# Reordering of the attention-to-expert transition: per-engine schedules, row scatters, early tile loads and the second rank product

A Trainium2 kernel in raw Bass, reviewed for correctness before it was run.

## The reference

~~~python
import numpy as np
import jax
import jax.numpy as jnp
def _softmax(x, axis=-1):
    return jax.nn.softmax(x, axis=axis)
def _gelu(x):
    return jax.nn.gelu(x, approximate=True)
def _silu(x):
    return jax.nn.silu(x)
def _sigmoid(x):
    return jax.nn.sigmoid(x)
def _layernorm(x, axis=-1, eps=1e-05):
    m = jnp.mean(x, axis=axis, keepdims=True)
    v = jnp.var(x, axis=axis, keepdims=True)
    return (x - m) / jnp.sqrt(v + eps)
def _scatter_add(tgt, idx, src, axis=0):
    return tgt.at[idx].add(src)
def _segment_sum(src, seg, n):
    return jax.ops.segment_sum(src, seg, n)
kernel_name = 'mk_flamingo_gated_d1_seqx_r4_a90fb8'
def setup_inputs(seed: int=0):
    np.random.seed(seed)
    _w = jnp.asarray
    def _rec_inputs():
        import jax
        import jax.numpy as jnp
        _rk = jax.random.key(seed)
        x = -0.0002928 + 1 * jax.random.normal(jax.random.fold_in(_rk, 1), (2, 1024, 256), jnp.float32)
        _lenS = 1024 - jax.random.randint(jax.random.fold_in(_rk, 7), (2,), 0, max(1, 1024 // 4) + 1, jnp.int32)
        _lenS2 = 77 - jax.random.randint(jax.random.fold_in(_rk, 8), (2,), 0, max(1, 77 // 4) + 1, jnp.int32)
        _ctx_1024P = jax.random.normal(jax.random.fold_in(_rk, 11), (2, 16, 256), jnp.float32)
        _ctx_1024c = jax.random.dirichlet(jax.random.fold_in(_rk, 511), 0.3 * jnp.ones((16,), jnp.float32), (2, 77))
        _ctx_1024t = jnp.einsum('bsk,bkd->bsd', _ctx_1024c, _ctx_1024P)
        _ctx_1024t = _ctx_1024t * jax.lax.rsqrt(jnp.mean(jnp.square(_ctx_1024t)) + 1e-12) * 0.953939
        ctx_1024 = -1.39393e-06 + 0.999914 * (_ctx_1024t + 0.3 * jax.random.normal(jax.random.fold_in(_rk, 611), (2, 77, 256), jnp.float32))
        _g = jax.random.normal(jax.random.fold_in(_rk, 9001), (2, 1), jnp.float32)
        _g = jnp.sign(_g) * jnp.maximum(jnp.abs(_g), 1.0) + (_g == 0) * 1.0
        g_xattn = _g[0]
        g_ffn = _g[1]
        return (x, ctx_1024, g_xattn, g_ffn)
    x, ctx_1024, g_xattn, g_ffn = _rec_inputs()
    def _L0_xattn_setup():
        import jax, jax.numpy as jnp
        import numpy as np
        D_MODEL = 256
        NUM_HEADS = 16
        HEAD_DIM = D_MODEL // NUM_HEADS
        B, S = (2, 512)
        def _split_heads(x):
            b, s, _ = x.shape
            return x.reshape(b, s, NUM_HEADS, HEAD_DIM).transpose(0, 2, 1, 3)
        key = jax.random.key(seed)
        ks = jax.random.split(key, 11)
        scale = 1.0 / np.sqrt(D_MODEL)
        inp = {'Q': jax.random.normal(ks[0], (B, S, D_MODEL), jnp.float32), 'K': jax.random.normal(ks[1], (B, S, D_MODEL), jnp.float32), 'V': jax.random.normal(ks[2], (B, S, D_MODEL), jnp.float32), 'Wq': jax.random.normal(ks[3], (D_MODEL, D_MODEL), jnp.float32) * scale, 'bq': jax.random.normal(ks[4], (D_MODEL,), jnp.float32) * scale, 'Wk': jax.random.normal(ks[5], (D_MODEL, D_MODEL), jnp.float32) * scale, 'bk': jax.random.normal(ks[6], (D_MODEL,), jnp.float32) * scale, 'Wv': jax.random.normal(ks[7], (D_MODEL, D_MODEL), jnp.float32) * scale, 'bv': jax.random.normal(ks[8], (D_MODEL,), jnp.float32) * scale, 'Wo': jax.random.normal(ks[9], (D_MODEL, D_MODEL), jnp.float32) * scale, 'bo': jax.random.normal(ks[10], (D_MODEL,), jnp.float32) * scale}
        return inp
    _L0_xattn_all = _L0_xattn_setup()
    _L0_xattn_in = {k: v for k, v in _L0_xattn_all.items() if k in ('Wq', 'bq', 'Wk', 'bk', 'Wv', 'bv', 'Wo', 'bo')}
    del _L0_xattn_all
    def _L0_ffn_setup():
        import jax, jax.numpy as jnp
        import numpy as np
        E = 8
        TOP_K = 2
        D = 256
        H = 2 * D
        key = jax.random.key(seed)
        k0, k1, k2, k3, k4 = jax.random.split(key, 5)
        scale = 0.02
        x = jax.random.normal(k0, (4, 512, D), dtype=jnp.float32)
        Wg = jax.random.normal(k1, (D, E), dtype=jnp.float32) * scale
        W1 = jax.random.normal(k2, (E, D, H), dtype=jnp.float32) * scale
        W2 = jax.random.normal(k3, (E, D, H), dtype=jnp.float32) * scale
        W3 = jax.random.normal(k4, (E, H, D), dtype=jnp.float32) * scale
        return {'x': x, 'Wg': Wg, 'W1': W1, 'W2': W2, 'W3': W3}
    _L0_ffn_all = _L0_ffn_setup()
    _L0_ffn_in = {k: v for k, v in _L0_ffn_all.items() if k in ('Wg', 'W1', 'W2', 'W3')}
    del _L0_ffn_all
    return {'x': x, 'ctx_1024': ctx_1024, 'g_xattn': g_xattn, 'g_ffn': g_ffn, 'L0_xattn_Wq': _L0_xattn_in['Wq'], 'L0_xattn_bq': _L0_xattn_in['bq'], 'L0_xattn_Wk': _L0_xattn_in['Wk'], 'L0_xattn_bk': _L0_xattn_in['bk'], 'L0_xattn_Wv': _L0_xattn_in['Wv'], 'L0_xattn_bv': _L0_xattn_in['bv'], 'L0_xattn_Wo': _L0_xattn_in['Wo'], 'L0_xattn_bo': _L0_xattn_in['bo'], 'L0_ffn_Wg': _L0_ffn_in['Wg'], 'L0_ffn_W1': _L0_ffn_in['W1'], 'L0_ffn_W2': _L0_ffn_in['W2'], 'L0_ffn_W3': _L0_ffn_in['W3']}
def reference(x, ctx_1024, g_xattn, g_ffn, L0_xattn_Wq, L0_xattn_bq, L0_xattn_Wk, L0_xattn_bk, L0_xattn_Wv, L0_xattn_bv, L0_xattn_Wo, L0_xattn_bo, L0_ffn_Wg, L0_ffn_W1, L0_ffn_W2, L0_ffn_W3):
    import jax
    import jax.numpy as jnp
    def _L0_xattn_ref(Q, K, V, Wq, bq, Wk, bk, Wv, bv, Wo, bo):
        import jax, jax.numpy as jnp
        import numpy as np
        D_MODEL = 256
        NUM_HEADS = 16
        HEAD_DIM = D_MODEL // NUM_HEADS
        B, S = (2, 512)
        def _split_heads(x):
            b, s, _ = x.shape
            return x.reshape(b, s, NUM_HEADS, HEAD_DIM).transpose(0, 2, 1, 3)
        q = _split_heads(Q @ Wq + bq)
        k = _split_heads(K @ Wk + bk)
        v = _split_heads(V @ Wv + bv)
        scores = jnp.einsum('bhqd,bhkd->bhqk', q, k) / jnp.sqrt(jnp.asarray(HEAD_DIM, q.dtype))
        attn = jax.nn.softmax(scores, axis=-1)
        out = jnp.einsum('bhqk,bhkd->bhqd', attn, v)
        out = out.transpose(0, 2, 1, 3).reshape(Q.shape[0], -1, D_MODEL)
        return out @ Wo + bo
    def _L0_ffn_ref(x, Wg, W1, W2, W3):
        import jax, jax.numpy as jnp
        import numpy as np
        E = 8
        TOP_K = 2
        D = 256
        H = 2 * D
        logits = jnp.einsum('bsd,de->bse', x, Wg)
        top_vals, top_idx = jax.lax.top_k(logits, TOP_K)
        probs = jax.nn.softmax(top_vals, axis=-1)
        onehot = jax.nn.one_hot(top_idx, E, dtype=x.dtype)
        weights = jnp.einsum('bsk,bske->bse', probs, onehot)
        out = jnp.zeros_like(x)
        for e in range(E):
            u = jnp.einsum('bsd,dh->bsh', x, W1[e])
            v = jnp.einsum('bsd,dh->bsh', x, W2[e])
            h = u * jax.nn.sigmoid(u) * v
            y = jnp.einsum('bsh,hd->bsd', h, W3[e])
            out = out + y * weights[..., e][..., None]
        return out
    x = x + jnp.tanh(g_xattn[0]) * _L0_xattn_ref(_layernorm(x, axis=-1), ctx_1024, ctx_1024, L0_xattn_Wq, L0_xattn_bq, L0_xattn_Wk, L0_xattn_bk, L0_xattn_Wv, L0_xattn_bv, L0_xattn_Wo, L0_xattn_bo)
    x = x + jnp.tanh(g_ffn[0]) * _L0_ffn_ref(_layernorm(x, axis=-1), L0_ffn_Wg, L0_ffn_W1, L0_ffn_W2, L0_ffn_W3)
    return x
_drawn_inputs = setup_inputs
def setup_inputs(seed=0):
    import zlib
    import numpy as np
    out = dict(_drawn_inputs(seed))
    spreads = {}
    factors = {'L0_xattn_bq': 5.116,
     'L0_xattn_bk': 8.0,
     'L0_ffn_Wg': 4.428,
     'L0_ffn_W1': 3.89,
     'L0_ffn_W2': 3.84,
     'L0_ffn_W3': 3.845}
    for name, (base, spread) in spreads.items():
        noise = np.random.default_rng([zlib.crc32(name.encode()), seed]).standard_normal(out[name].shape)
        drawn = base * np.exp(spread * noise) if base else spread * noise
        out[name] = jnp.asarray(drawn.astype(out[name].dtype))
    for name, factor in factors.items():
        out[name] = (out[name] * factor).astype(out[name].dtype)
    return out
~~~

## The kernel before

This version passed the check below.

Parts that the change does not touch are left out, as marked.

~~~python
from contextlib import ExitStack
import concourse.bass as bass
from concourse import mybir
P = 128
ALU = mybir.AluOpType
ACT = mybir.ActivationFunctionType
AX_X = mybir.AxisListType.X
F32 = mybir.dt.float32
BF16 = mybir.dt.bfloat16
I32 = mybir.dt.int32
U32 = mybir.dt.uint32
F32R = mybir.dt.float32r
def middle(t, low, high):
    return low <= t < high if isinstance(t, int) else True
def run_steps(eng, step, first, last):
    with eng.Fori(first // 2, last // 2) as i:
        for parity in range(2):
            step(i * 2 + parity, parity, i)
def flamingo_layer(nc, x, ctx, g_xattn, g_ffn, wq, bq, wk, bk, wv, bv, wo, bo, wg, w1, w2, w3, out):
    B, S, D = x.shape
    KEYS = ctx.shape[1]
    HD = 16
    HEADS = D // HD
    E, _, HID = w1.shape
    DK = D // P
    HK = HID // P
    T = B * S
    TT = T // P
    HEADS_HALF = P // HD
    FLAT = HEADS * KEYS
    PCH = -(-FLAT // P)
    VW = HD + 1
    BANK_HEADS = 6
    TOPK = 2
    SQ = 1.0 / float(HD) ** 0.5
    EPS = 1e-5
    META = 4
    ROW = D + META
    CAPACITY = T + P
    XS_ROWS = E * CAPACITY + P
    NT = T * TOPK // P + E - 1
    GROUPS = ((0, TT // 2), (TT // 2, TT))
    NG = len(GROUPS)
    NGT = max(b - a for a, b in GROUPS)
    READY = [-(-(b * P * TOPK - E * (P - 1)) // P) for _, b in GROUPS[:-1]] + [NT]
    COLS = max(b - a for a, b in zip([0] + READY, READY))
    LOOP_A = (6, 12)
    LOOP_E = ((NT - 1 - (NT - 1 - 16) // 2 * 2, NT - 1),)
    SCHEDULE = ([("A", t) for t in range(LOOP_A[0])] + [("loop A",) + LOOP_A, ("top", 0, 0), ("top", 0, 1), ("A", 12),
                 ("weights", 0), ("A", 13), ("slots", 0), ("A", 14), ("A", 15), ("tables", 0), ("A", 16),
                 ("A", 17), ("E", 0), ("A", 18), ("E", 1), ("A", 19), ("top", 1, 0), ("top", 1, 1), ("E", 2),
                 ("ranks", 1), ("slots", 1), ("E", 3), ("weights", 1), ("E", 4), ("tables", 1), ("E", 5)]
                + [("E", j) for j in range(6, LOOP_E[0][0])] + [("loop E",) + r for r in LOOP_E]
                + [("E", NT - 1), ("E", NT)])
    SPLIT = (2, 2 + 2 * E)
    PIECE = 512
    PIECES = 3 * DK * HID // PIECE
    RANK_STEP = 12
    assert HID == PIECE and PIECES == 6 and HK * D == 2 * PIECE
    assert B == 2 and S % P == 0 and DK == 2 and HEADS == 16 and TT % 2 == 0 and NT % 2 == 1
    head0 = [c * P // KEYS for c in range(PCH)]
    heads_in = [min(c * P + P - 1, FLAT - 1) // KEYS - head0[c] + 1 for c in range(PCH)]
    SPAN = max(heads_in)
    xs = nc.dram_tensor("sorted_rows", (XS_ROWS, ROW), F32).ap()
    acc = nc.dram_tensor("accumulator", (T + P, D), F32).ap()
    vflat_dram = nc.dram_tensor("values_by_head", (B, PCH * P, VW), F32).ap()
    with ExitStack() as stack:
        def sb(name, shape, dt=F32):
            return stack.enter_context(nc.sbuf_tensor(name, shape, dt))
        def sem(name):
            return stack.enter_context(nc.semaphore(name))
        bank = [stack.enter_context(nc.psum_tensor(f"bank{i}", [P, 512], F32)) for i in range(6)]
        score_banks = stack.enter_context(nc.psum_tensor("score_banks", [P, 2, 512], F32))
        ident = sb("ident", [P, P])
        ones_f = sb("ones_f", [P, P])
        before_b = sb("before_b", [P, P], BF16)
# ... lines 77 to 96 left out
        wl_sb = low_area[:, 0:E * low_words].bitcast(BF16).rearrange("p (e c n) -> p e c n", e=E, c=PIECES)
        w_piece = sb("w_piece", [P, 3, PIECE])
        pad_rows = w_piece[:, 0, 0:ROW]
        xTh = sb("xTh", [P, DK, P], F32R)
        hTh = sb("hTh", [P, HK, P], F32R)
        setup_at = [(E - 1) * low_words]
        def setup_buffer(words, partitions=P):
# ... lines 104 to 115 left out
        rows = sb("rows", [P, TT, ROW])
        x_sb = x1 = rows[:, :, 0:D]
        mv1 = sb("mv1", [P, TT, 2])
        var1 = sb("var1", [P, TT])
# ... lines 120 to 166 left out
        NV = NG * E
# ... lines 168 to 276 left out
        N_POOL_SETUP = [0]
# ... lines 278 to 295 left out
        def _(pool):
# ... lines 297 to 325 left out
            pool.iota(desc_i, pattern=[[-1, E]], base=E, channel_multiplier=0).then_inc(pool_step, 1)
            pool.iota(cap_base_i, pattern=[[CAPACITY, E]], base=0, channel_multiplier=0).then_inc(pool_step, 1)
            pool.iota(tile_no_i, pattern=[[1, NT]], base=0, channel_multiplier=0).then_inc(pool_step, 1)
            pool.iota(tile_128_i, pattern=[[P, TT]], base=0, channel_multiplier=0).then_inc(pool_step, 1)
# ... lines 330 to 358 left out
            def residual(t):
                pool.tensor_tensor(x1[:, t, :], x_sb[:, t, :], bo_sb[:, :], ALU.add).then_inc(residual_ready, 1)
            def normalise_x1(t):
                p = t % 2
# ... lines 363 to 369 left out
                if t >= 1:
                    pool.wait_ge(probsT_in_psum, chunk_groups(t + 2, 2))
                pool.tensor_scalar(xg[:, :], x1[:, t, :], rstd2[:, p:p + 1], shift2[:, p:p + 1],
                                   ALU.mult, ALU.add).then_inc(xg_ready, 1)
            def keep_rows(t):
                p = t % 2
                pool.wait_ge(acc_written, 16 * (t + 1))
                pool.tensor_scalar(rows[:, t, 0:D], x1[:, t, :], rstd2[:, p:p + 1], shift2[:, p:p + 1],
                                   ALU.mult, ALU.add).then_inc(rows_kept, 1)
            def scatter(t):
                for c in range(TOPK):
                    pool.indirect_dma_start(
                        out=xs, out_offset=bass.IndirectOffsetOnAxis(ap=slot[c][:, t:t + 1].bitcast(U32), axis=0),
                        in_=rows[:, t, :], in_offset=None).then_inc(rows_scattered[0 if t < GROUPS[0][1] else 1], 16)
            def add_rows(j):
                pool.wait_ge(y_ready, j + 1)
                if j >= 1:
                    pool.wait_ge(y_added, j * 16)
                pool.indirect_dma_start(
                    out=acc, out_offset=bass.IndirectOffsetOnAxis(ap=ids[:, j:j + 1].bitcast(U32), axis=0),
                    in_=y_sb[j % 2], in_offset=None, compute_op=ALU.add).then_inc(y_added, 16)
            def load_high(e):
                if e >= 1:
                    pool.wait_ge(w_high_loaded, 16 * 3 * e)
                for w, at in ((w1[e], 0), (w2[e], 2), (w3[e], 4)):
                    pool.dma_start(wh_sb[:, e, at:at + 2, :].rearrange("p c n -> p (c n)").rearrange(
                        "p (k n) -> p k n", n=w.shape[1]), w.rearrange("(k p) n -> p k n", p=P)).then_inc(w_high_loaded, 16)
            def split_low(t):
                e, at = (t - SPLIT[0]) // 2, t % 2 * 3 + 2
                pool.wait_ge(w_high_loaded, 16 * 3 * (e + 1))
                pool.wait_ge(w_piece_loaded[2], (t - SPLIT[0] + 1) * 16)
                pool.tensor_tensor(wl_sb[:, e, at, :], w_piece[:, 2, :], wh_sb[:, e, at, :].bitcast(F32),
                                   ALU.subtract).then_inc(w_low_ready[2], 1)
            pool.wait_ge(stats1_ready, 1)
            scale_x(0, B)
            normalise_x(0)
            load_high(0)
            normalise_x(1)
            pool.wait_ge(stats1_ready, 2)
            scale_x(B, TT)
            pool.wait_ge(bo_loaded, 16)
            pool.wait_ge(tanh_ready, 1)
            pool.tensor_scalar(bo_sb[:, :], bo_sb[:, :], tg[:, 0:1], 0.0, ALU.mult, ALU.add).then_inc(residual_ready, 1)
            pool.wait_ge(residual_ready, 1)
            residual(0)
            to_scatter = []
            for what, *at in SCHEDULE:
                if what == "loop A":
                    steps = range(*at)
                elif what in ("A", "E"):
                    steps = at[:1]
                elif what == "loop E":
                    steps = range(*at)
                else:
                    steps = ()
                for t in steps:
                    if what in ("A", "loop A"):
                        if t == SPLIT[1]:
                            pool.wait_ge(w_low_ready[0], SPLIT[1] - SPLIT[0])
                            pool.memset(pad_rows, 0.0).then_inc(pad_ready, 1)
                            pool.wait_ge(pad_ready, 1)
                            pool.iota(pad_rows[:, D:D + 1].bitcast(I32), pattern=[[0, 1]], base=T,
                                      channel_multiplier=1).then_inc(pad_ready, 1)
                        if t + 1 < TT:
                            residual(t + 1)
                        if 3 <= t < TT + 3:
                            normalise_x1(t - 3)
                        if 4 <= t < TT + 4:
                            keep_rows(t - 4)
                        if t + 2 < TT:
                            normalise_x(t + 2)
                        if SPLIT[0] <= t < SPLIT[1]:
                            split_low(t)
                        if t % 2 == 1 and (t + 1) // 2 < E:
                            load_high((t + 1) // 2)
                    elif t >= 1:
                        if t == 1:
                            pool.wait_ge(acc_written, 16 * (TT + 1))
                        add_rows(t - 1)
                    if to_scatter:
                        n = 3
                        for u in to_scatter[:n]:
                            scatter(u)
                        del to_scatter[:n]
                if (what, *at) in (("slots", 0), ("weights", 1)):
                    g = at[0]
                    pool.wait_ge(slots_ready, 2 * g + 2)
                    pool.wait_ge(rows_kept, GROUPS[g][1])
                    to_scatter += range(*GROUPS[g])
            assert not to_scatter
        @block.sync
        def _(sp):
            sp.dma_start(ctx_sb[:, :, :], ctx.rearrange("b k d -> k b d")).then_inc(ctx_loaded, 16)
            for w, dst in ((wk, wk_sb), (wv, wv_sb)):
                sp.dma_start(dst[:, :, :], w.rearrange("(k p) n -> p k n", p=P)).then_inc(kv_weights_loaded, 16)
            x_rows = x.rearrange("b s d -> (b s) d")
            for b in range(B):
                sp.dma_start(tiles_of(x_sb, b)[:, 0:1, :], token_view(x_rows, b)[:, 0:1, :]).then_inc(x_first_loaded, 16)
            sp.dma_start(wq_sb, wq.rearrange("(k p) n -> p k n", p=P)).then_inc(wq_loaded, 16)
            for b in range(B):
                sp.dma_start(tiles_of(x_sb, b)[:, 1:, :], token_view(x_rows, b)[:, 1:, :]).then_inc(x_loaded, 16)
            for w, dst in ((wo, wo_sb), (wg, wg_sb[:, :, :])):
                sp.dma_start(dst, w.rearrange("(k p) n -> p k n", p=P)).then_inc(wo_loaded, 16)
            sp.wait_ge(v_ready, B + 1)
            for b in range(B):
                sp.dma_start(vflat_dram[b, 0:FLAT, :].rearrange("(h k) w -> k h w", h=HEADS),
                             v_sb[:, b, :, :]).then_inc(v_stored, 16)
            sp.wait_ge(v_stored, 16 * B)
            sp.wait_ge(vflat_cleared, 1)
            full = FLAT // P
            for b in range(B):
                sp.dma_start(vflat[:, b, 0:full, :],
                             vflat_dram[b, 0:full * P, :].rearrange("(c p) w -> p c w", p=P)).then_inc(vflat_loaded, 16)
                sp.dma_start(vflat[0:FLAT - full * P, b, full, :],
                             vflat_dram[b, full * P:FLAT, :]).then_inc(vflat_loaded, 16)
            for step in range(SPLIT[0], TT + 3):
                t = step - 3
                if t >= 0:
                    sp.wait_ge(x1_ready, t + 1)
                    if t >= 1:
                        sp.wait_ge(acc_written, 16 * t)
                    row = t % B * S + t // B * P
                    sp.dma_start(acc[row:row + P, :], x1[:, t, :]).then_inc(acc_written, 16)
                if step < SPLIT[1]:
                    e, half = (step - SPLIT[0]) // 2, step % 2
                    for k in range(3):
                        n = (step - SPLIT[0]) * 3 + k
                        if n >= 3:
                            sp.wait_ge(w_low_ready[k], n // 3)
                        w, c = (w1, w2, w3)[(half * 3 + k) // 2], (half * 3 + k) % 2
                        rows_of = DK * P // 2 * (1 if w is not w3 else HK // DK)
                        sp.dma_start(w_piece[:, k, :].rearrange("p (k n) -> p k n", n=w.shape[2]),
                                     w[e, c * rows_of:(c + 1) * rows_of, :].rearrange("(k p) n -> p k n", p=P)
                                     ).then_inc(w_piece_loaded[k], 16)
            sp.wait_ge(pad_ready, 2)
            sp.wait_ge(acc_written, 16 * TT)
            sp.dma_start(acc[T:T + P, :], pad_rows[:, 0:D]).then_inc(acc_written, 16)
            sp.dma_start(xs[E * CAPACITY:XS_ROWS, :], pad_rows).then_inc(padding_written, 16)
            def load(j, parity, pair=None):
                if not isinstance(j, int) or j >= 2:
                    sp.wait_ge(xT_in_psum, j - 1)
                    sp.wait_ge(meta_ready, j - 1)
                row = sp.value_load(tile_row_i[0:1, bass.ds(j, 1)], min_val=0, max_val=XS_ROWS - P)
                sp.dma_start(xt[:, parity, :], xs[bass.ds(row, P), :]).then_inc(tile_loaded[parity], 16)
            sp.wait_ge(tables_ready, 1)
            sp.wait_ge(rows_scattered[0], 16 * TOPK * (GROUPS[0][1] - GROUPS[0][0]))
            sp.wait_ge(probsT_in_psum, 3 * TT)
            for j in range(READY[0]):
                load(j, j % 2)
            sp.wait_ge(tables_ready, 2)
            for e in range(E):
                n = sp.value_load(counts_i[0:1, e:e + 1], min_val=0, max_val=T)
                sp.dma_start(xs[bass.ds(n + e * CAPACITY, P), :], pad_rows).then_inc(padding_written, 16)
            sp.wait_ge(padding_written, 16 * (E + 1))
            sp.wait_ge(rows_scattered[1], 16 * TOPK * (GROUPS[1][1] - GROUPS[1][0]))
            first = READY[0] + READY[0] % 2
            for j in range(READY[0], first):
                load(j, j % 2)
            run_steps(sp, load, first, NT - 1)
            load(NT - 1, (NT - 1) % 2)
            sp.wait_ge(y_added, 16 * NT)
            sp.dma_start(out.rearrange("b s d -> (b s) d"), acc[0:T, :]).then_inc(out_written, 16)
            sp.wait_ge(out_written, 16)
        @block.scalar
        def _(act):
            act.dma_start(bk_sb[:, :], bk.rearrange("(k p) -> p k", p=P), allow_slow_non_contiguous=True).then_inc(bk_loaded, 16)
# ... lines 536 to 550 left out
            def attention_step(t, parity, pair):
# ... lines 552 to 557 left out
                for g in range(3):
                    of_probs = middle(t, 1, TT + 1)
                    if of_probs or (g == 2 and middle(t, 3, TT + 3)):
                        rows_too = g == 2 and middle(t, 3, TT + 3)
                        c0, c1 = 4 * g if of_probs else PCH, 4 * g + 4 if g < 2 or rows_too else PCH
                        act.wait_ge(probsT_in_psum, chunk_groups(t, g))
                        act.copy(probsT[:, c0:c1, :].rearrange("p k n -> p (k n)"),
# ... lines 565 to 578 left out
            def expert_step(j, parity, pair):
                other = 1 - parity
                if middle(j, 0, NT):
                    act.wait_ge(u_in_psum, j + 1)
                    if not isinstance(j, int) or j >= 1:
                        act.wait_ge(h_ready, j)
                    act.activation(silu, u_psum, ACT.Silu).then_inc(silu_ready, 1)
# ... lines 586 to 590 left out
                if middle(j, 1, NT + 1):
                    act.wait_ge(meta_ready, j)
                    act.wait_ge(y_in_psum, j)
                    if not isinstance(j, int) or j >= 3:
                        act.wait_ge(y_added, (j - 2) * 16)
                    act.activation(y_sb[other], y_psum, ACT.Copy, scale=weight[:, bass.ds(j - 1, 1)]).then_inc(y_ready, 1)
            def softmax_exp(g):
                act.wait_ge(gap_ready, g + 1)
                n = GROUPS[g][1] - GROUPS[g][0]
                act.activation(egap[:, 0:n], gap[:, 0:n], ACT.Exp).then_inc(egap_ready, 1)
            for what, *at in SCHEDULE:
                if what == "A":
                    attention_step(at[0], at[0] % 2, at[0] // 2)
                elif what == "loop A":
                    run_steps(act, attention_step, *at)
                elif what == "E":
                    if at[0] == 0:
                        evacuate_xT(0, 0)
                    expert_step(at[0], at[0] % 2, at[0] // 2)
                elif what == "loop E":
                    run_steps(act, expert_step, *at)
                elif what == "top" and at[1] == TOPK - 1:
                    softmax_exp(at[0])
        @block.tensor
        def _(pe):
# ... lines 616 to 639 left out
            def project_q(t, parity):
# ... lines 641 to 645 left out
                ins.then_inc(q_in_psum, 1)
            def rank_products(g):
                n = GROUPS[g][1] - GROUPS[g][0]
                pe.wait_ge(sel_ready, g + 1)
# ... lines 650 to 653 left out
            def attention_step(t, parity, pair):
# ... lines 655 to 667 left out
                if middle(t, 2, TT + 2):
                    pe.wait_ge(o_ready, t - 1)
                    if middle(t, 3, TT + 2) and not (isinstance(t, int) and t < 3):
                        pe.wait_ge(x1_ready, t - 2)
                    for k in range(DK):
                        ins = pe.transpose(bank_o[:, k * P:(k + 1) * P], o_sb[:, k * P:(k + 1) * P], ident[:, :])
# ... lines 674 to 678 left out
                for g in range(3):
                    of_probs = middle(t, 1, TT + 1)
                    of_rows = g == 2 and middle(t, 3, TT + 3)
                    if of_probs or of_rows:
                        if middle(t, 2, TT + 3) or g == 2:
# ... lines 684 to 703 left out
                if middle(t, 1, TT + 3):
                    if middle(t, 2, TT + 3):
                        pe.wait_ge(pv_bank_read, t - 1)
                    if middle(t, 3, TT + 3):
                        pe.wait_ge(probsT_ready, chunk_groups(t, 2))
                        for k in range(DK):
                            ins = pe.matmul(logits_psum, probsT[:, PCH + k, :], wg_sb[:, k, :],
                                            start=k == 0, stop=k == DK - 1)
                        if isinstance(t, int) and t > TT:
                            ins.then_inc(pv_in_psum, 1)
                    if isinstance(t, int) and t == RANK_STEP:
                        rank_products(0)
                    if middle(t, 1, TT + 1):
                        pe.wait_ge(probsT_ready, t * 3)
# ... lines 718 to 735 left out
            def products(psum, high, low, e, piece0, finished, low_ready=None, count=None):
                chunks = high.shape[1]
                width = psum.shape[1]
                at = [(piece0 + k * width // PIECE, k * width % PIECE) for k in range(chunks)]
                for k, (c, n) in enumerate(at):
                    pe.matmul(psum, high[:, k, :], wh_sb[:, bass.ds(e, 1), c, n:n + width], start=k == 0, stop=False)
                for k, (c, n) in enumerate(at):
                    pe.matmul(psum, upper(high[:, k, :]), wl_sb[:, bass.ds(e, 1), c, n:n + width], start=False, stop=False)
                if low_ready is not None:
                    pe.wait_ge(low_ready, count)
                for k, (c, n) in enumerate(at):
                    ins = pe.matmul(psum, low[:, k, :], wh_upper[:, bass.ds(e, 1), c, n:n + width, 1],
                                    start=False, stop=k == chunks - 1)
                ins.then_inc(finished, 1)
            def expert_of(j):
                return pe.value_load(tile_expert_i[0:1, bass.ds(j, 1)], min_val=0, max_val=E - 1)
            def expert_step(j, parity, e, e_before):
                other = 1 - parity
                e_next = None
                if middle(j, 0, NT):
                    pe.wait_ge(xTl_ready, j + 1)
                    products(u_psum, xTh, xTl, e, 0, u_in_psum)
                if middle(j, 1, NT + 1):
                    if isinstance(j, int) and j == NT:
                        pe.wait_ge(h_ready, NT)
                    for k in range(HK):
                        ins = pe.transpose(hT_psum[:, k * P:(k + 1) * P], h[:, k * P:(k + 1) * P], ident[:, :])
                    ins.then_inc(hT_in_psum, 1)
                if middle(j, 0, NT):
                    products(v_psum, xTh, xTl, e, 2, v2_in_psum)
                if middle(j, 0, NT - 1):
                    e_next = expert_of(j + 1)
                    transpose_x(j + 1, other)
                if middle(j, 1, NT + 1):
                    if not isinstance(j, int) or j >= 2:
                        pe.wait_ge(y_ready, j - 1)
                    pe.wait_ge(hTh_ready, j)
                    products(y_psum, hTh, hTl, e_before, 4, y_in_psum, hTl_ready, j)
                return e_next
            e_before = e = None
            for what, *at in SCHEDULE:
                if what == "A":
                    attention_step(at[0], at[0] % 2, at[0] // 2)
                elif what == "loop A":
                    run_steps(pe, attention_step, *at)
                elif what == "E":
                    if at[0] == 0:
                        pe.wait_ge(tables_ready, 1)
                        for k in range(3):
                            pe.wait_ge(w_low_ready[k], 2 * E)
                        pe.wait_ge(shifted_ready, TT)
                        transpose_x(0, 0)
                        e = expert_of(0)
                    if at[0] == 1:
                        pe.wait_ge(x1_ready, TT)
                    if at[0] == READY[0] - 1:
                        pe.wait_ge(tables_ready, 2)
                    e_before, e = e, expert_step(at[0], at[0] % 2, e, e_before)
                elif what == "loop E":
                    kept = [pe.alloc_register(f"expert_kept{i}") for i in range(2)]
                    for reg, value in zip(kept, (e_before, e)):
                        pe.reg_mov(reg, value)
                    def kept_expert(i):
                        return bass.RuntimeValue.of_register_unchecked(kept[i]).with_bounds(min_val=0, max_val=E - 1)
                    with pe.Fori(at[0] // 2, at[1] // 2) as i:
                        e_before, e = kept_expert(0), kept_expert(1)
                        for parity in range(2):
                            e_before, e = e, expert_step(i * 2 + parity, parity, e, e_before)
                        for reg, value in zip(kept, (e_before, e)):
                            pe.reg_mov(reg, value)
                    e_before, e = kept_expert(0), kept_expert(1)
                elif what == "ranks":
                    pe.wait_ge(pv_bank_read, TT + 2)
                    rank_products(at[0])
        @block.vector
        def _(dve):
            steps = [0]
            def done(ins):
                steps[0] += 1
                ins.then_inc(dve_step, 1)
                dve.wait_ge(dve_step, steps[0])
            dve.memset(v_sb[:, :, :, HD:VW], 1.0).then_inc(v_ready, 1)
            dve.memset(vflat[:, :, :, :], 0.0).then_inc(vflat_cleared, 1)
            def stats_x(t0, t1):
                for t in range(t0, t1):
                    ins = dve.bn_stats(st1[:, t, :], x_sb[:, t, :])
                done(ins)
                for t in range(t0, t1):
                    ins = dve.bn_aggr(mv1[:, t, :], st1[:, t, :])
                ins.then_inc(stats1_ready, 1)
            dve.wait_ge(x_first_loaded, 16 * B)
            stats_x(0, B)
# ... lines 828 to 851 left out
            def attention_step(t, parity, pair):
# ... lines 853 to 867 left out
                if middle(t, 2, TT + 4):
                    if not middle(t, 2, TT + 2):
                        dve.wait_ge(pv_in_psum, t - 1)
                    if isinstance(t, int) and t == RANK_STEP + 1:
                        copy_ranks(0)
                    if middle(t, 4, TT + 4):
                        dve.tensor_copy(logits[:, bass.ds(t - 4, 1), :], logits_psum.unsqueeze(1)).then_inc(pv_bank_read, 1)
                    else:
                        dve.engine_nop().then_inc(pv_bank_read, 1)
                if middle(t, 0, TT):
                    dve.wait_ge(scores_in_psum, t + 1)
# ... lines 879 to 894 left out
                if middle(t, 2, TT + 2):
                    dve.wait_ge(attn_in_psum, t - 1)
                    dve.wait_ge(residual_ready, t)
                    dve.scalar_tensor_tensor(out=x1[:, bass.ds(t - 2, 1), :], in0=bank_o[:, D:2 * D].unsqueeze(1),
                                             scalar=tg[:, 0:1], in1=x1[:, bass.ds(t - 2, 1), :],
                                             op0=ALU.mult, op1=ALU.add).then_inc(x1_ready, 1)
                if middle(t, 2, TT + 2):
                    dve.wait_ge(x1_ready, t - 1)
                if middle(t, *SPLIT):
                    split_low(t, parity, pair, 0)
                if middle(t, 2, TT + 2):
                    dve.bn_stats(st2[:, parity, :], x1[:, bass.ds(t - 2, 1), :]).then_inc(st2_ready, 1)
                if middle(t, *SPLIT):
                    split_low(t, parity, pair, 1)
            def split_low(t, parity, pair, k):
                if k == 0:
                    dve.wait_ge(w_high_loaded, pair * 16 * 3)
                dve.wait_ge(w_piece_loaded[k], (t - SPLIT[0] + 1) * 16)
                at = bass.ds(pair - 1, 1)
                dve.tensor_tensor(wl_sb[:, at, 3 * parity + k, :], w_piece[:, k, :].unsqueeze(1),
                                  wh_sb[:, at, 3 * parity + k, :].bitcast(F32), ALU.subtract).then_inc(w_low_ready[k], 1)
            def top(g, c):
                t0, t1 = GROUPS[g]
                n = t1 - t0
                source = logits[:, t0:t1, :] if c == 0 else logits2[:, 0:n, :]
                tmp, hot = scratch[:, 0:n, :], onehot[c][:, 0:n, :]
                if c == 0:
                    dve.wait_ge(pv_bank_read, t1 + 2)
                done(dve.tensor_reduce(best[c][:, 0:n], source, AX_X, ALU.max))
                done(dve.tensor_tensor(tmp, source, bcast(best[c][:, 0:n], 2, E), ALU.is_equal))
# ... lines 925 to 933 left out
            def copy_ranks(g):
                n = GROUPS[g][1] - GROUPS[g][0]
                dve.wait_ge(ranks_in_psum, g + 1)
                done(dve.tensor_copy(ranks[:, :, 0:n, :], ranks_psum[:, :, 0:n, :]))
            def slots(g):
                t0, t1 = GROUPS[g]
                n = t1 - t0
# ... lines 941 to 952 left out
                done(dve.tensor_tensor(totals[:, :, 0:n], totals[:, :, 0:n], bcast(cap_base[:, :], 2, n), ALU.add))
                done(dve.tensor_tensor(position[:, 0:n, :], ranks[:, 0, 0:n, :], totals[:, :, 0:n].rearrange("p e t -> p t e"), ALU.add))
                for c in range(TOPK):
                    done(dve.tensor_tensor(scratch[:, 0:n, :], position[:, 0:n, :], onehot[c][:, 0:n, :], ALU.mult))
                    done(dve.tensor_reduce(slot_f[c][:, 0:n], scratch[:, 0:n, :], AX_X, ALU.add))
                    done(dve.tensor_copy(slot[c][:, t0:t1], slot_f[c][:, 0:n]))
                dve.engine_nop().then_inc(slots_ready, 1)
            def weights(g):
                t0, t1 = GROUPS[g]
                n = t1 - t0
# ... lines 963 to 970 left out
                dve.engine_nop().then_inc(slots_ready, 1)
            def tables(g):
                j0, j1 = ([0] + READY)[g], READY[g]
                cols, nv = j1 - j0, (g + 1) * E
                last = g == NG - 1
                if last:
                    marks_area, passed_area, weighted_words = past_area, past_area, weighted_area
                else:
                    marks_area, passed_area = weighted_area, weighted_area[:, E * TT:]
                    weighted_words = passed_area[:, cols * nv:]
                marks = marks_area[:, 0:E * TT].rearrange("p (e t) -> p e t", e=E)
                if last:
                    done(dve.tensor_tensor(marks, bcast(counts[:, g, :], 2, TT), bcast(tile_128[:, :], 1, E), ALU.is_gt))
                else:
                    done(dve.tensor_tensor(marks[:, :, 0:TT - 1], bcast(counts[:, g, :], 2, TT - 1),
                                           bcast(tile_128[:, 1:TT], 1, E), ALU.is_ge))
                done(dve.tensor_reduce(blocks[:, g, :], marks if last else marks[:, :, 0:TT - 1], AX_X, ALU.add))
                if g == 0:
                    done(dve.tensor_copy(blocks_new[:, 0, :], blocks[:, 0, :]))
                else:
                    done(dve.tensor_tensor(blocks_new[:, g, :], blocks[:, g, :], blocks[:, g - 1, :], ALU.subtract))
                flat = "p g e -> p (g e)"
# ... lines 993 to 1006 left out
                done(dve.tensor_tensor(wt, passed[:, :, 0:nv - 1], bcast(step_v[:, 0:nv - 1], 1, cols), ALU.mult))
                row = tile_row[:, 0:cols]
                done(dve.tensor_reduce(row, wt, AX_X, ALU.add))
                done(dve.scalar_tensor_tensor(out=row, in0=tile_no[:, j0:j1], scalar=float(P), in1=row,
                                              op0=ALU.mult, op1=ALU.add))
                if last:
                    used = tile_used[:, 0:cols]
                    done(dve.tensor_scalar(used.unsqueeze(2), passed[:, :, nv - 1:nv], -1.0, 1.0, ALU.mult, ALU.add))
                    done(dve.tensor_scalar(row, row, float(-E * CAPACITY), None, ALU.add))
                    done(dve.tensor_tensor(row, row, used, ALU.mult))
                    done(dve.tensor_scalar(row, row, float(E * CAPACITY), None, ALU.add))
                    dve.tensor_copy(counts_i[:, :], counts[:, g, :])
                dve.tensor_copy(tile_row_i[:, j0:j1], row).then_inc(tables_ready, 1)
            def meta(j, parity):
                dve.wait_ge(tile_loaded[parity], (j // 2) * 16 + 16)
# ... lines 1022 to 1030 left out
                                  ALU.subtract).then_inc(xTl_ready, 1)
            def expert_step(j, parity, pair):
                other = 1 - parity
                if middle(j, 0, NT):
                    if isinstance(j, int) and j == 0:
                        dve.wait_ge(probs_ready, TT)
                    meta(j, parity)
                if middle(j, 1, NT + 1):
                    dve.wait_ge(hTh_ready, j)
                    dve.tensor_tensor(hTl.rearrange("p k n -> p (k n)"), hT_psum,
                                      hTh.rearrange("p k n -> p (k n)").bitcast(F32),
                                      ALU.subtract).then_inc(hTl_ready, 1)
                if middle(j, 0, NT):
                    dve.wait_ge(silu_ready, j + 1)
                    dve.wait_ge(v2_in_psum, j + 1)
                    dve.tensor_tensor(h, silu, v_psum, ALU.mult).then_inc(h_ready, 1)
                if middle(j, 0, NT - 1):
                    low_xT(j + 1, other)
            for what, *at in SCHEDULE:
                if what == "A":
                    attention_step(at[0], at[0] % 2, at[0] // 2)
                elif what == "loop A":
                    run_steps(dve, attention_step, *at)
                elif what == "E":
                    if at[0] == 0:
                        low_xT(0, 0)
                    expert_step(at[0], at[0] % 2, at[0] // 2)
                elif what == "loop E":
                    run_steps(dve, expert_step, *at)
                elif what == "top":
                    top(*at)
                elif what == "ranks":
                    copy_ranks(at[0])
                else:
                    {"slots": slots, "weights": weights, "tables": tables}[what](at[0])
_INS = ['x', 'ctx_1024', 'g_xattn', 'g_ffn', 'L0_xattn_Wq', 'L0_xattn_bq', 'L0_xattn_Wk', 'L0_xattn_bk', 'L0_xattn_Wv',
        'L0_xattn_bv', 'L0_xattn_Wo', 'L0_xattn_bo', 'L0_ffn_Wg', 'L0_ffn_W1', 'L0_ffn_W2', 'L0_ffn_W3']
_OUTS = [((2, 1024, 256), 'float32')]
def kernel(**inputs):
# ... lines 1070 to 1075 left out
    for name in _INS:
        a = _np.ascontiguousarray(inputs[name])
        arrays[f"in_{name}_dram"] = a
        args.append(nc.dram_tensor(f"in_{name}_dram", a.shape, _mybir.dt.from_np(a.dtype), kind="ExternalInput").ap())
    for i, (shape, dtype) in enumerate(_OUTS):
        dt = _mybir.dt.from_np(_np.dtype(dtype))
        args.append(nc.dram_tensor(f"out_{i}_dram", shape, dt, kind="ExternalOutput").ap())
# ... lines 1083 to 1087 left out
~~~

## The change

The change shortens the hand-over from the attention phase to the expert phase. Vector and Pool follow a second order, `AHEAD`, which runs attention step 18 before expert step 0. Sync loads the first two expert tiles before it stores the last `x1` tile and the padding rows. The group 1 rank products move inside tensor expert step 2, and group 1 weights now precede slots, so that the remaining scatters start one step earlier.

~~~diff
--- before.py
+++ after.py
@@ -47,15 +47,19 @@
     LOOP_A = (6, 12)
     LOOP_E = ((NT - 1 - (NT - 1 - 16) // 2 * 2, NT - 1),)
     SCHEDULE = ([("A", t) for t in range(LOOP_A[0])] + [("loop A",) + LOOP_A, ("top", 0, 0), ("top", 0, 1), ("A", 12),
                  ("weights", 0), ("A", 13), ("slots", 0), ("A", 14), ("A", 15), ("tables", 0), ("A", 16),
-                 ("A", 17), ("E", 0), ("A", 18), ("E", 1), ("A", 19), ("top", 1, 0), ("top", 1, 1), ("E", 2),
-                 ("ranks", 1), ("slots", 1), ("E", 3), ("weights", 1), ("E", 4), ("tables", 1), ("E", 5)]
+                 ("A", 17), ("E", 0), ("A", 18), ("A", 19), ("top", 1, 0), ("E", 1), ("top", 1, 1), ("E", 2),
+                 ("ranks", 1), ("weights", 1), ("slots", 1), ("E", 3), ("E", 4), ("tables", 1), ("E", 5)]
                 + [("E", j) for j in range(6, LOOP_E[0][0])] + [("loop E",) + r for r in LOOP_E]
                 + [("E", NT - 1), ("E", NT)])
     SPLIT = (2, 2 + 2 * E)
     PIECE = 512
     PIECES = 3 * DK * HID // PIECE
+    AHEAD = list(SCHEDULE)
+    AHEAD.remove(("A", TT + 2))
+    AHEAD.insert(AHEAD.index(("A", TT + 1)) + 1, ("A", TT + 2))
+    RANK_EXPERT_STEP = 2
     RANK_STEP = 12
     assert HID == PIECE and PIECES == 6 and HK * D == 2 * PIECE
     assert B == 2 and S % P == 0 and DK == 2 and HEADS == 16 and TT % 2 == 0 and NT % 2 == 1
     head0 = [c * P // KEYS for c in range(PCH)]
@@ -412,9 +416,9 @@
             pool.tensor_scalar(bo_sb[:, :], bo_sb[:, :], tg[:, 0:1], 0.0, ALU.mult, ALU.add).then_inc(residual_ready, 1)
             pool.wait_ge(residual_ready, 1)
             residual(0)
             to_scatter = []
-            for what, *at in SCHEDULE:
+            for what, *at in AHEAD:
                 if what == "loop A":
                     steps = range(*at)
                 elif what in ("A", "E"):
                     steps = at[:1]
@@ -441,18 +445,17 @@
                         if SPLIT[0] <= t < SPLIT[1]:
                             split_low(t)
                         if t % 2 == 1 and (t + 1) // 2 < E:
                             load_high((t + 1) // 2)
-                    elif t >= 1:
+                    n = 3 if what == "A" else 2
+                    for u in to_scatter[:n]:
+                        scatter(u)
+                    del to_scatter[:n]
+                    if what in ("E", "loop E") and t >= 1:
                         if t == 1:
                             pool.wait_ge(acc_written, 16 * (TT + 1))
                         add_rows(t - 1)
-                    if to_scatter:
-                        n = 3
-                        for u in to_scatter[:n]:
-                            scatter(u)
-                        del to_scatter[:n]
-                if (what, *at) in (("slots", 0), ("weights", 1)):
+                if what == "slots":
                     g = at[0]
                     pool.wait_ge(slots_ready, 2 * g + 2)
                     pool.wait_ge(rows_kept, GROUPS[g][1])
                     to_scatter += range(*GROUPS[g])
@@ -481,31 +484,27 @@
                 sp.dma_start(vflat[:, b, 0:full, :],
                              vflat_dram[b, 0:full * P, :].rearrange("(c p) w -> p c w", p=P)).then_inc(vflat_loaded, 16)
                 sp.dma_start(vflat[0:FLAT - full * P, b, full, :],
                              vflat_dram[b, full * P:FLAT, :]).then_inc(vflat_loaded, 16)
-            for step in range(SPLIT[0], TT + 3):
-                t = step - 3
-                if t >= 0:
-                    sp.wait_ge(x1_ready, t + 1)
-                    if t >= 1:
-                        sp.wait_ge(acc_written, 16 * t)
-                    row = t % B * S + t // B * P
-                    sp.dma_start(acc[row:row + P, :], x1[:, t, :]).then_inc(acc_written, 16)
-                if step < SPLIT[1]:
-                    e, half = (step - SPLIT[0]) // 2, step % 2
-                    for k in range(3):
-                        n = (step - SPLIT[0]) * 3 + k
-                        if n >= 3:
-                            sp.wait_ge(w_low_ready[k], n // 3)
-                        w, c = (w1, w2, w3)[(half * 3 + k) // 2], (half * 3 + k) % 2
-                        rows_of = DK * P // 2 * (1 if w is not w3 else HK // DK)
-                        sp.dma_start(w_piece[:, k, :].rearrange("p (k n) -> p k n", n=w.shape[2]),
-                                     w[e, c * rows_of:(c + 1) * rows_of, :].rearrange("(k p) n -> p k n", p=P)
-                                     ).then_inc(w_piece_loaded[k], 16)
-            sp.wait_ge(pad_ready, 2)
-            sp.wait_ge(acc_written, 16 * TT)
-            sp.dma_start(acc[T:T + P, :], pad_rows[:, 0:D]).then_inc(acc_written, 16)
-            sp.dma_start(xs[E * CAPACITY:XS_ROWS, :], pad_rows).then_inc(padding_written, 16)
+            def store_x1(t):
+                sp.wait_ge(x1_ready, t + 1)
+                if t >= 1:
+                    sp.wait_ge(acc_written, 16 * t)
+                row = t % B * S + t // B * P
+                sp.dma_start(acc[row:row + P, :], x1[:, t, :]).then_inc(acc_written, 16)
+            for step in range(*SPLIT):
+                if step >= 3:
+                    store_x1(step - 3)
+                e, half = (step - SPLIT[0]) // 2, step % 2
+                for k in range(3):
+                    n = (step - SPLIT[0]) * 3 + k
+                    if n >= 3:
+                        sp.wait_ge(w_low_ready[k], n // 3)
+                    w, c = (w1, w2, w3)[(half * 3 + k) // 2], (half * 3 + k) % 2
+                    rows_of = w.shape[1] // 2
+                    sp.dma_start(w_piece[:, k, :].rearrange("p (k n) -> p k n", n=w.shape[2]),
+                                 w[e, c * rows_of:(c + 1) * rows_of, :].rearrange("(k p) n -> p k n", p=P)
+                                 ).then_inc(w_piece_loaded[k], 16)
             def load(j, parity, pair=None):
                 if not isinstance(j, int) or j >= 2:
                     sp.wait_ge(xT_in_psum, j - 1)
                     sp.wait_ge(meta_ready, j - 1)
@@ -513,9 +512,16 @@
                 sp.dma_start(xt[:, parity, :], xs[bass.ds(row, P), :]).then_inc(tile_loaded[parity], 16)
             sp.wait_ge(tables_ready, 1)
             sp.wait_ge(rows_scattered[0], 16 * TOPK * (GROUPS[0][1] - GROUPS[0][0]))
             sp.wait_ge(probsT_in_psum, 3 * TT)
-            for j in range(READY[0]):
+            for j in range(2):
+                load(j, j)
+            store_x1(TT - 1)
+            sp.wait_ge(pad_ready, 2)
+            sp.wait_ge(acc_written, 16 * TT)
+            sp.dma_start(acc[T:T + P, :], pad_rows[:, 0:D]).then_inc(acc_written, 16)
+            sp.dma_start(xs[E * CAPACITY:XS_ROWS, :], pad_rows).then_inc(padding_written, 16)
+            for j in range(2, READY[0]):
                 load(j, j % 2)
             sp.wait_ge(tables_ready, 2)
             for e in range(E):
                 n = sp.value_load(counts_i[0:1, e:e + 1], min_val=0, max_val=T)
@@ -762,8 +768,11 @@
                         ins = pe.transpose(hT_psum[:, k * P:(k + 1) * P], h[:, k * P:(k + 1) * P], ident[:, :])
                     ins.then_inc(hT_in_psum, 1)
                 if middle(j, 0, NT):
                     products(v_psum, xTh, xTl, e, 2, v2_in_psum)
+                if isinstance(j, int) and j == RANK_EXPERT_STEP:
+                    pe.wait_ge(pv_bank_read, TT + 2)
+                    rank_products(1)
                 if middle(j, 0, NT - 1):
                     e_next = expert_of(j + 1)
                     transpose_x(j + 1, other)
                 if middle(j, 1, NT + 1):
@@ -803,11 +812,8 @@
                             e_before, e = e, expert_step(i * 2 + parity, parity, e, e_before)
                         for reg, value in zip(kept, (e_before, e)):
                             pe.reg_mov(reg, value)
                     e_before, e = kept_expert(0), kept_expert(1)
-                elif what == "ranks":
-                    pe.wait_ge(pv_bank_read, TT + 2)
-                    rank_products(at[0])
         @block.vector
         def _(dve):
             steps = [0]
             def done(ins):
@@ -1045,9 +1051,9 @@
                     dve.wait_ge(v2_in_psum, j + 1)
                     dve.tensor_tensor(h, silu, v_psum, ALU.mult).then_inc(h_ready, 1)
                 if middle(j, 0, NT - 1):
                     low_xT(j + 1, other)
-            for what, *at in SCHEDULE:
+            for what, *at in AHEAD:
                 if what == "A":
                     attention_step(at[0], at[0] % 2, at[0] // 2)
                 elif what == "loop A":
                     run_steps(dve, attention_step, *at)
~~~

## The check

The check is the build for the chip, then a run in the instruction-level simulator with its race detector on. The run must end, and the outputs must be finite and agree with the reference within bounds. The ways it can end:

A. it passes
B. a data race: two accesses to the same memory (SBUF, PSUM or DRAM) that nothing orders, a PSUM bank conflict among them
C. a semaphore race: a wait that different increments can meet, or an increment or clear that is not ordered with a wait and can change what the wait sees
D. deadlock or hang: instructions wait on each other for ever, whether the build finds the cycle, the simulator stops, or the run times out
E. NaN or inf turns up in an output or on the way
F. wrong values: finite, but they differ from the reference by more than the check allows
G. a read of memory that was never written or still holds another tile's data, or an access out of bounds
H. the build refuses the kernel: no space, an operand or instruction that the hardware rules do not allow, or a check of the builder such as low-precision accumulation
I. the chip stops the program with an error

## The review, before the run

Constants: TT=16, E=8, NT=39, READY=[9, 39], SPLIT=(2, 18), LOOP_E=(16, 38). Scalar and tensor run A17, E0, A18, A19, E1. Vector and Pool run A17, A18, E0, A19, with E1 after.

**Crossed order, E0 against A18.** Vector A18 waits `pv_in_psum` >= 17. Tensor raises it once per step from 1 to 18, so A17 supplies 17, before tensor E0. Tensor A18 waits `pv_bank_read` >= 17, which vector A18 supplies. Vector A19 waits for 18, from tensor A18. Tensor E0 needs only `low_xT(0, 0)`, which vector issues after A18. No cycle.

**Sync order.** `store_x1(15)` now follows `load(0)` and `load(1)`, and Pool A19 blocks in `keep_rows(15)` on `acc_written` 256. The loads need all 16 group 0 scatters. Pool issues them in A14 (3 tiles), A15 (3) and A16 (2), before it can block. `tables_ready` 1 comes after vector A15 and `probsT_in_psum` 48 from tensor A16. `keep_rows(14)` at Pool A18 needs 240, which the last trip of `range(*SPLIT)` stores. Safe.

**`acc_written`.** Each store waits for the previous one, the padding store waits for 256, and Pool E1 waits for 272. No count can be met by another DMA.

**Waits formerly implied by sync order.** `load(0)` used to follow `x1_ready` 16 and `pad_ready` 2.
- PSUM: tensor E0 still waits `w_low_ready[k]` >= 16. Vector raises slot 0 in A17 only after it has read `bank_o` and waited for `x1_ready` 16. `bank_o` and the pv result of tile 15 are therefore read before E0 writes any bank.
- SBUF: `xt` is declared in omitted lines and may share space. The explicit `probsT_in_psum` 48 wait covers tensor's `probs` reads through A16. It would not cover `o_sb`, `probsT` or `xg`. This place deserves the least trust.

**DRAM `xs`.** Tiles 0 to 8 are full blocks of group 0 rows. The tail padding write and the group 1 scatters touch other rows, and such loads already overlapped them before. `padding_written` still totals 16*9.

**Rank products in E2.** The `pv_bank_read` 18 wait comes from vector A19. `sel_ready` 2 comes from `top(1, 1)`, which follows vector E1 and needs only tensor and scalar E1. Vector E2 comes later, so there is no cycle. The previous version copied ranks while tensor E3 could write the u, hT, v, xT and y areas, so the rank bank is apart from them. As the Trainium skill's "PSUM — Partial Sum Buffer" states, a group's first matmul clears bits only in its own bank and quadrants, so this group does not disturb the expert groups.

**Scalar.** `softmax_exp(1)` still precedes E2. It waits for `gap_ready` 2 from `top(1, 1)`, which needs only E1 work.

**Weights before slots, group 1.** `slots_ready` rises once in each, so Pool's `2 * g + 2` = 4 covers both. Group 0 already ran weights first. What is new includes `ranks` staying live across `weights(1)` and `logits2` across vector E1. Either is a fault only if omitted declarations overlap them with temporaries; small separate buffers are likelier.

**Pool scatters.** Group 1 issues two tiles each in E3, E4, E5 and E6, so `assert not to_scatter` holds. `rows_kept` 16 is met in A19. Sync needs `rows_scattered[1]` only for tile 9, which tensor E8 consumes. `add_rows` still runs for 0 to 38, giving `y_added` 16*39.

**Parity and load reuse.** `load(2)` waits `xT_in_psum` 1 and `meta_ready` 1 as before.

**Indices.** `w.shape[1] // 2` gives 128 for w1 and w2 and 256 for w3, as before. `("A", 18)` occurs once, so its removal and insertion are well defined. The tensor loop's ignored `"ranks"` entry is replaced by `RANK_EXPERT_STEP`.

**Numerics.** No operand, dtype or formula changes.

Chances: A 0.77, B 0.09, C 0.02, D 0.05, E 0.01, F 0.03, G 0.01, H 0.01, I 0.01.

Forecast: A

## The result

The version passed the check.

## Which parts matter

Each of these was run through the same check:

- the change without its part at lines 517 to 766 (from `for j in range(READY[0]):`) of the kernel before: deadlocked ("DeadlockException: Deadlock detected! / simulate(): machine quiescent with 7 timeline(s) still parked — deadlock: /   core 0 I-1510: parked on SemWait { wait: SyncWait { sync_type: semaphore, id: 185, ant_name: Some("y_in_psum"), wait_mode: sem_ge_imm, wait_value: Some(3), wait_reg: None }, receive_overhead_ns: 4 }")
- the change without its part at lines 807 to 1049 (from `elif what == "ranks":`) of the kernel before: failed with a data race ("PsumBankConflict: PSUM bank conflict (core 0): PE WRITE(bank2) and the earlier DVE READ(bank2) both use PSUM bank 2, partitions 0-31, and nothing orders them: the earlier instruction is DVE instruction #335 and engine PE is only synchronized with DVE instructions through #332. Two engines may not access one 2048-byte PSUM bank within the same 32-partition quadrant at the same time, reads included and whether or not their bytes overlap (here partitions 0-127 on DVE and 0-127 on PE): the bank is one single-ported RAM per partition and the hardware does not")

## Why

The version passed. The places below carried the risk. The two runs with a part left out bear on some of them, and the rest is read from the code.

**Rank products inside expert step 2.** In vector's order, `copy_ranks(1)` comes after `expert_step(2)` and before `expert_step(3)`. It waits `dve.wait_ge(ranks_in_psum, g + 1)`, that is 2. Tensor issues the products inside step 2, behind `pe.wait_ge(pv_bank_read, TT + 2)`. That wait needs 18, and vector reaches 18 in `("A", 19)`, which it does before its step 2. So that wait closes no cycle.

The run without lines 517 to 766 dropped this call while the old `"ranks"` branch was gone too, so group 1 ranks were never produced. In code order:
- Vector stops at `copy_ranks(1)`, before the third increment of `hTl_ready`, which belongs to its step 3.
- Tensor in step 3 waits for `hTl_ready` 3 inside `products`, before it raises `y_in_psum` for the third time.
- Scalar in step 3 waits `act.wait_ge(y_in_psum, j)` with 3, which is the value in the tool message.

The same run also dropped `store_x1(TT - 1)` and the padding stores. Pool would then never see 256 in `keep_rows(15)`. By the printed code, that loss alone would let scalar pass `y_in_psum` 3 and stop at `y_added` 16. The message therefore points at the missing rank call. The two losses were not run apart.

**One rank product, not two.** The run without lines 807 to 1049 kept the old `"ranks"` branch, and put vector back on `SCHEDULE`. Tensor then computed group 1 ranks in step 2 and again after it. The second pass waits only for `pv_bank_read` and `sel_ready`, in the lines shown. Neither says that vector has finished `copy_ranks(1)`. The reported conflict, a PE write after an unordered DVE read of bank 2, fits this. The message names no statement and the bank of `ranks_psum` is in omitted lines, so this is an inference. Vector's E0-then-A18 order alone is the less likely cause, because both engines already had that order in the earlier passing version. It was not run alone.

**Late store of tile 15.** Sync loads tiles 0 and 1 first, and neither load waits on expert work. `store_x1(TT - 1)` then brings `acc_written` to 256, which releases Pool's `keep_rows(15)`. That call overwrites the same `rows` bytes and waits `pool.wait_ge(acc_written, 16 * (t + 1))`, so the store has landed. The padding store brings 272, which Pool needs before its first `add_rows`.

A small slip here would be to put the store after all nine loads. Scalar in step 3 would wait for `y_added` 16, Pool would be held before `add_rows(0)`, and the later loads would wait for expert tiles that scalar cannot finish. This was not run, and it assumes one `meta_ready` increment per tile.

**Scatters of group 1.** `weights` and `slots` each raise `slots_ready` once, so Pool's `2 * g + 2` covers both in either order. A wait of `2 * g + 1` would let Pool scatter after `weights`, before the slots exist (not run). Eight tiles at two per step go out in expert steps 3 to 6.

**Vector and Pool ahead of tensor.** Vector's step 18 needs `pv_in_psum` 17, which tensor raises in step 17, before its expert step 0.

The evidence does not test the `AHEAD` list on Pool alone, the swap of `weights` and `slots`, or the new place of the two early loads. It shows only that all of them together pass.

## On a chip

A simulator pass says nothing shown here about whether the hand-over became faster. The moved scatters are issued by Pool, and the Trainium skill's "SBUF — State Buffer" states that Vector instructions in a two-port mode lock out the descriptor writing for such DMAs, so their overlap with Vector work has to be measured. The orderings traced above rest on semaphores and on each engine's program order, not on timing.

## The review in hindsight

The review chose the right letter. The deciding steps were the `AHEAD` counts ("No cycle.") and the rank section, where it placed `pv_bank_read` 18 in vector step 19 and `sel_ready` 2 before vector step 2. The deadlock run bears out how much hangs on that call.

One gap: it recorded that the `"ranks"` entry "is replaced by `RANK_EXPERT_STEP`" and did not say that the insertion and the removal only work together. The printed code showed this: `copy_ranks(1)` has no other producer, and the lines shown of `rank_products` hold no wait for the copy.

It gave the least trust to `xt` sharing space with older buffers. The pass shows no unordered access there; the declaration is in omitted lines.

## What to carry to other kernels

When a producer is moved to another place in one engine's program, check that the old call is gone and the new one is present: a missing one left waits that nothing met, and a run with the old branch kept failed on a PSUM bank write that nothing ordered after an earlier Vector read. A product that was safe as a single write may have no wait for its reader, so a repeat is not harmless. When a store moves behind loads, count what its increment releases on the other engines and confirm that those loads need none of it.
